# A change to a kernel

A Trainium2 kernel in raw Bass. Each change is traced through the code before it is run; then its result is given, and at the end why.

## The inputs

From the reference program:

~~~python
kernel_name = 'mk_cond_resid_d4_seqx_r4_9d0153'
~~~

The reference program's inputs, by name, type and shape:

~~~text
x: float32 [32, 64, 1024]
itok_B_78_3631: int32 [32]
itok_B_0_15: int32 [32]
itok_B_1_14: int32 [32]
itok_B_2_6: int32 [32]
L0_cond_log_dt: float32 [64]
L0_cond_C: float32 [64, 64, 2]
L0_cond_log_A_real: float32 [64, 64]
L0_cond_A_imag: float32 [64, 64]
L0_cond_D: float32 [64]
L1_cond_weight: float32 [16, 1024, 1024]
L2_cond_weight: float32 [16, 1024, 1024]
L3_cond_W_gate: float32 [2752, 1024]
L3_cond_W_up: float32 [2752, 1024]
L3_cond_W_down: float32 [1024, 2752]
L3_cond_A_gate: float32 [1, 16, 16, 1024]
L3_cond_B_gate: float32 [1, 16, 2752, 16]
L3_cond_A_up: float32 [1, 16, 16, 1024]
L3_cond_B_up: float32 [1, 16, 2752, 16]
L3_cond_A_down: float32 [1, 16, 16, 2752]
L3_cond_B_down: float32 [1, 16, 1024, 16]
~~~

## The kernel

This version passes the check below. Parts that the changes do not touch are left out, as marked.

~~~python
import math
from contextlib import ExitStack
import concourse.bass as bass
from concourse import mybir
F32 = mybir.dt.float32
F32R = mybir.dt.float32r
I32 = mybir.dt.int32
ALU = mybir.AluOpType
ACT = mybir.ActivationFunctionType
P = 128
B, H, L = 32, 64, 1024
LT = L // P
ROWS = B * H
NS = 64
KB = 32
KPAD = P + L
CH = 8
NCHUNK = H // CH
AHEAD = 2
TG = 2
RING = 4
PAIRS = CH // TG
assert PAIRS == RING == 4
WC = 4
WK = LT // 2
WN = L // 2
NPICK = 16
STEPS = (B + NPICK) // 2
SPARE = 3
assert STEPS <= B
FF = 2752
FT = -(-FF // P)
HALF = FF % P
TILE = 512
NTILE = ROWS // TILE
TB = TILE // H
R = 16
NST = 2
SEQ = B // NST
GR = 4
GS = SEQ // GR
GC = GS * H
KH = LT // 2
OPS_AT = 32768
ROWS_AT = OPS_AT + (18 * TILE + TILE) * 4
SPLIT = 8
GATHERED = SEQ * 3 * 16
TURN = 4
# ... lines 49 to 54 stand in the diff
B11, T2, B21, T1, T3, T4, B22 = range(7)
K0, K1 = S3, S4
HI = [6, 0, 8, 1, 12, 10, 4]
LO = [7, 3, 9, 2, 13, 11, 5]
CHUNK_HI = [6, 8, 0, 2]
CHUNK_LO = [7, 9, 1, 3]
P1, P6, P2, L11, P5, P7, P4, L21, L22, P3, L12 = range(1, 12)
USED = (P1, P6, P2, P5, P7, P4, P3)
V_U2, V_G0, V_SILU0, V_U4, V_U3, V_UP1, V_UP0, V_ACT0, V_RANK1, V_G1, V_SILU1, V_ACT1 = range(1, 13)
BANK_A, BANK_B, BANK_C, BANK_D, BANK_E, BANK_F, BANK_AD = range(7)
RANK_BANK = (1, 2)
PLACE_BANK, PLACE_REST = (6, 1), (4, 0)
SPANS = ((0, 3 * H), (5 * H, 8 * H), (2 * H, 6 * H))
TERMS_AT = (0, 4 * H, 7 * H)
TERMS = 11 * H
WHOLE_SPANS = ((0, 4 * H), (4 * H, 8 * H), (2 * H, 6 * H))
RANK_ROWS = (((0, 0, 48), (48, 0, 48), (96, 0, 32)),
             ((0, 80, 48), (48, 80, 48), (96, 96, 32)),
             ((0, 48, 32), (32, 48, 32), (64, 32, 64)))
RANK_LOADS = 16 * sum(len(pieces) for pieces in RANK_ROWS)
CHOSEN = (((0, 0, 48), (48, 64, 48), (96, 0, 32)),
          ((0, 16, 48), (48, 80, 48), (96, 32, 32)),
          ((0, 48, 16), (16, 0, 16), (32, 112, 16), (48, 64, 16), (64, 32, 32), (96, 0, 32)))
assert GC == 4 * H and 2 * GC == TILE and TERMS_AT[2] + GC == TERMS
GROUPS = 5
DOWN = ("d1", "d5", "l11", "d2", "d6", "l21", "d4", "d7", "l12", "d3", "l22")
SIDES = {p: GROUPS if p[0] == "d" else 2 for p in DOWN}
ROWS_OF = {p: GROUPS if p[0] == "d" else 1 for p in DOWN}
SIDE_AT = {p: sum(SIDES[q] for q in DOWN[:i]) for i, p in enumerate(DOWN)}
ROW_AT = {p: sum(ROWS_OF[q] for q in DOWN[:i]) for i, p in enumerate(DOWN)}
NSIDE, NROW = sum(SIDES.values()), sum(ROWS_OF.values())
PANELS = [(p, g) for p in DOWN for g in range(SIDES[p])]
ROW_END = [SIDE_AT[p] + (g if p[0] == "d" else 1) for p in DOWN for g in range(ROWS_OF[p])]
SIDE_FROM = {"d1": (0, 0), "d5": (1, 0), "d6": (0, 0), "d2": (0, 1), "d7": (1, 1), "d4": (1, 1), "d3": (0, 1)}
ROW_FROM = {"d1": (0, 0), "d5": (0, 0), "d6": (1, 1), "d2": (0, 1), "d7": (0, 0), "d4": (0, 1), "d3": (1, 1)}
QUARTER = {"l11": (0, 0), "l12": (0, 1), "l21": (1, 0), "l22": (1, 1)}
SUMMED_SIDE = ("d5", "d6", "d7", "d3")
SUMMED_ROW = ("d5", "d6", "d4", "d7")
RAWS = 3
BANKS = {"d1": 0, "d5": 4, "d2": 0, "l11": 0, "d6": 4, "d4": 0, "l21": 0, "d7": 4, "d3": 0, "l12": 0, "l22": 4}
NSUM, NTAKE = 4 * GROUPS, 14
AFTER_SHORT = tuple(SIDE_AT[p] for p in ("d2", "d4", "d3"))
def at_step(st, u, e):
    return u * 11 + (st * 11 * FT + e)
def emptied(st, u, v):
    return u * 12 + (st * 12 * FT + v)
def strips_done(st, u):
    return u * STRIPS + st * FT * STRIPS
def sides(st, n):
    return st * NSIDE + n
def row_panels(st, k):
    return st * NROW + k
def landed_in(st, n, per):
    return st * ((per + RAWS - 1 - n % RAWS) // RAWS) + n // RAWS + 1
def cut_count(st, u, i):
    return u * 7 + (st * 7 * FT + i + 1)
def ranks_in(st, u):
    return u * RANK_LOADS + (st * FT * RANK_LOADS + RANK_LOADS)
def acts_out(st, u):
    return u * 32 + (st * (FT + 1) * 32 + 32)
PI = float.fromhex("0x1.921fb4p+1")
TWO_PI = 2 * math.pi
TWO_PI_1 = 6.28125
TWO_PI_2 = TWO_PI - TWO_PI_1
LN2_1 = 0.693359375
LN2_2 = math.log(2) - LN2_1
MAGIC = 1.5 * 2 ** 23
def build(nc, ins, out):
    with ExitStack() as ctx:
        sem = lambda name: ctx.enter_context(nc.semaphore(name))
        def sb(stack, name, shape, dt=F32):
            return stack.enter_context(nc.sbuf_tensor(name, shape, dt))
        kpad = nc.dram_tensor("kpad", [H, KPAD], F32).ap()
        xs = nc.dram_tensor("kept_rows", [P, B, LT, H], F32).ap()
        acts = nc.dram_tensor("kept_acts", [NST, 2, FT, P, TILE], F32).ap()
        lora_a = nc.dram_tensor("picked_a", [NST, GR, P, 2, GS, LT * R], F32).ap()
        lora_ad = nc.dram_tensor("picked_ad", [NST, P, SEQ, FT, R], F32).ap()
        lora_b = nc.dram_tensor("picked_b", [NST, FT, P, 2, 2 * P], F32).ap()
        lora_bd = nc.dram_tensor("picked_bd", [NST, 2, 2, HALF, LT, P], F32).ap()
        Xs = ExitStack()
        X = sb(Xs, "X", [P, B + SPARE, LT, H])
        region = nc.sbuf_base
        REGION = 100 * 1024
        with ExitStack() as s:
            toep = sb(s, "toep", [P, RING, TG, L])
            u = sb(s, "u", [P, RING, TG, LT, B])
            urev = sb(s, "urev", [P, RING, TG, LT, B])
# ... lines 142 to 216 left out
        with placed(OPS_AT) as s:
# ... lines 218 to 222 left out
            rows = [sb(s, f"rows{k}", [P, KH, TILE], F32R) for k in range(14)]
# ... lines 224 to 279 left out
        ps = ctx.enter_context(nc.psum_tensor("ps", [P, 8, 512], F32))
# ... lines 281 to 293 left out
        u_in = [sem(f"u_in{i}") for i in range(RING)]
        toep_in = [sem(f"toep_in{i}") for i in range(RING)]
# ... lines 296 to 386 left out
        def bank(i):
            return ps[:, i, :]
        @block.sync
        def _(sp):
# ... lines 391 to 399 left out
            def load_toeplitz(g, i):
                base = kpad[bass.ds(g * TG, TG), 1:1 + L]
                src = bass.AP(tensor=base.tensor, offset=base.offset, ap=[[1, P], [KPAD, TG], [1, L]])
                sp.dma_start(toep[:, i], src).then_inc(toep_in[i], 16)
            def load_first_toeplitz():
                for e in range(TG):
                    base = kpad[e:e + 1, 1:1 + L]
                    src = bass.AP(tensor=base.tensor, offset=base.offset, ap=[[1, P], [KPAD, 1], [1, L]])
                    sp.dma_start(toep[:, 0, e:e + 1], src).then_inc(first_toep if e == 0 else toep_in[0], 16)
            def reload(c, k):
                q = c * PAIRS + k
                sp.wait_ge(conv_done, q - (RING - 1))
                if k == PAIRS:
                    sp.wait_ge(k_out, c * 16 + 32)
                load_toeplitz(q, k % RING)
                sp.wait_ge(x1_done, q - (RING - 1))
                load_inputs(q, k % RING)
            for q in range(RING):
# ... lines 418 to 426 left out
            for q in range(1, RING):
                load_toeplitz(q, q)
            with sp.Fori(0, NCHUNK - 1) as c:
                for k in range(PAIRS):
                    reload(c, RING + k)
            for k in range(RING, PAIRS):
# ... lines 433 to 463 left out
            def first_loads():
# ... lines 465 to 478 left out
                for k in range(2):
                    part = slice(k * SEQ, (k + 1) * SEQ)
# ... lines 481 to 503 left out
            def store_acts(st, u):
                rows = HALF if isinstance(u, int) and u == 0 else P
                for j, (act_, ready) in enumerate(((s0, V_ACT0), (s1, V_ACT1))):
                    sp.wait_ge(evict, emptied(st, u, ready))
                    sp.dma_start(acts[st, j, bass.ds(u, 1), 0:rows].rearrange("a p w -> (a p) w"),
                                 act_[0:rows]).then_inc(act_out, 16)
# ... lines 510 to 524 left out
            def load_side(st, n):
# ... lines 526 to 540 left out
                mine = slice(half * TILE, (half + 1) * TILE)
# ... lines 542 to 629 left out
            end = (NST - 1) * NTAKE
            sp.wait_ge(half_taken, 1)
            sp.dma_start(out[NTILE - 1, :, :, 0:2], resid[1][:, :, 0:2]).then_inc(last_out, 16)
            for ready, o in ((10, 2), (12, 4), (14, 6)):
                mine = slice(o, o + 2)
                sp.wait_ge(taken, end + ready)
# ... lines 636 to 638 left out
        def _(pool):
# ... lines 640 to 657 left out
            def gather_inner(st, s, units=slice(0, FT)):
# ... lines 659 to 663 left out
                ranks = slice(units.start * R, units.stop * R)
                pool.dma_start(lora_ad[st, :, s, units].rearrange("p u r -> p (u r)"),
                               ins["lora_ad"][one, :, ranks].rearrange("a p w -> (a p) w")).then_inc(landed(st, units), 16)
            def gather_outer(st, s, units=slice(0, FT)):
                one = picked(st, s)
                g, rows = s // GS, slice(s % GS * R, (s % GS + 1) * R)
                mine = slice(s % TB * R, (s % TB + 1) * R)
                pool.dma_start(lora_b[st, units, mine, s // TB],
                               ins["lora_b"][one, units].rearrange("a u r w -> (a u) r w")).then_inc(landed(st, units), 16)
                if units.stop == FT:
                    pool.dma_start(lora_bd[st, g // 2, g % 2, rows].rearrange("r o w -> r (o w)"),
# ... lines 675 to 679 left out
            def store(st, ready, j, half):
                pool.wait_ge(taken, st * NTAKE + ready)
                mine = slice(4 * half, 4 * half + 4)
                pool.dma_start(out[2 * st + j, :, :, mine], resid[j][:, :, mine]).then_inc(y_out, 16)
            def load_residual(tile):
                pool.wait_ge(x_saved[tile // 2], 16)
                for part in range(4):
                    mine = slice(2 * part, 2 * part + 2)
# ... lines 688 to 695 left out
            def down_loads(st):
                for ended, tile, part in ((4, 0, None), (7, 1, None), (9, None, 0), (11, None, 1), (13, None, 2), (16, None, 3)):
                    if part is not None and st:
                        continue
# ... lines 700 to 704 left out
            for s in range(SEQ // 2):
                gather_inner(0, s, slice(0, SPLIT))
# ... lines 707 to 724 left out
            for s in range(SEQ // 2, SEQ):
                gather_inner(0, s, slice(0, SPLIT))
            for s in range(SEQ):
                pool.wait_ge(conv_done, 2 * s + 1)
                gather_outer(0, s, slice(0, SPLIT))
# ... lines 730 to 750 left out
            for s in range(SEQ):
                gather_inner(0, s, slice(SPLIT, FT))
                gather_outer(0, s, slice(SPLIT, FT))
# ... lines 754 to 769 left out
        def _(act):
# ... lines 771 to 780 left out
            def kernel_out(c):
# ... lines 782 to 784 left out
                nc.scalar.activation(ksb[:], ps[0:KB, KBANK, 0:CH * KB].rearrange("a (c b) -> a c b", c=CH),
# ... lines 786 to 805 left out
            def step_rows_hi(seqs, g, half):
                act.wait_ge(chunk_done, g * WC + (2 * half + 2))
                mine = slice(half * WK, (half + 1) * WK)
# ... lines 809 to 860 left out
            def operand_hi(i, src):
                copy(rows[HI[i]][:], src).then_inc(bop_hi, 1)
            def rows_hi_of(i, j, half):
                copy(by_rows(rows[HI[i]][:]), rows_in(0, j, half)).then_inc(bop_hi, 1)
            def blocks_hi_of(i, j, half):
                for k in range(KH):
                    b0 = j * TB
                    copy(rows[HI[i]][:, k].rearrange("p (b h) -> p b h", h=H),
# ... lines 869 to 874 left out
            def projection_hi(st, g, half):
# ... lines 876 to 883 left out
                mine = slice(half * KH, (half + 1) * KH)
# ... lines 885 to 901 left out
            def ranks_placed(st, j):
                act.wait_ge(placed_done, st * 2 + j + 1)
                ends = 3 * H
                copy(tm[:, j, :, 0:2 * TERMS_AT[1]].rearrange("p c (k w) -> p c k w", k=2)[:, :, :, 0:ends],
                     ps[:, PLACE_BANK[j]:PLACE_BANK[j] + 2, 0:2 * ends].rearrange("p c (k w) -> p c k w", k=2))
# ... lines 907 to 918 left out
            def hi(st, u, i):
# ... lines 920 to 923 left out
                else:
                    k = (S1, S2, S3, S4).index(i)
                    first = isinstance(u, int) and u == 1
                    act.wait_ge(sums, u * 4 + (st * 4 * (FT - 1) - 4 + ((1, 2, 3, 4) if first else (1, 3, 2, 4))[k]))
# ... lines 928 to 1035 left out
            def first_carry(st):
# ... lines 1037 to 1039 left out
                copy(carry, ps[:, 0:4]).then_inc(carried, 1)
# ... lines 1041 to 1134 left out
        def _(dve):
# ... lines 1136 to 1155 left out
            V.memset(tick[:, 0:1], 0.0).then_inc(conv_free, RING)
# ... lines 1157 to 1213 left out
            def add_conv(c, i):
# ... lines 1215 to 1217 left out
                V.tensor_tensor(out=mi, in0=bank(i % RING).rearrange("p (e w) -> p e w", e=2),
                                in1=lmask[:].rearrange("p l b -> p (l b)").unsqueeze(1)
                                .to_broadcast([P, 2, LT * B]), op=ALU.mult).then_inc(conv_free, 1)
                dve.wait_ge(conv_free, q + (RING + 1))
                V.tensor_tensor(out=X[:, 0:B].rearrange("p b l h -> p h l b")[:, bass.ds(c * CH + 2 * i, 2)],
                                in0=masked[:, i % 2], in1=u[:, i % RING],
# ... lines 1224 to 1237 left out
            half, whole = ex[:, 10:12], ex[:, 4:6]
# ... lines 1239 to 1247 left out
            turn_op(V.tensor_scalar(whole, half, 1 / TWO_PI, None, ALU.mult))
# ... lines 1249 to 1255 left out
            turn_op(V.tensor_scalar(whole, whole, MAGIC, -MAGIC, ALU.add, ALU.add))
# ... lines 1257 to 1259 left out
            turn_op(V.scalar_tensor_tensor(out=ex[:, 8:10], in0=whole, scalar=-TWO_PI_1, in1=half,
# ... lines 1261 to 1264 left out
            turn_op(V.scalar_tensor_tensor(out=ex[:, 8:10], in0=whole, scalar=-TWO_PI_2, in1=ex[:, 8:10],
# ... lines 1266 to 1431 left out
            def add_last_conv():
                i = PAIRS - 1
                chan = (NCHUNK - 1) * CH + 2 * i
                for n, (e, first, end) in enumerate(((0, 0, LT), (1, 0, WK), (1, WK, LT))):
                    if first:
# ... lines 1437 to 1439 left out
                    done = ps[:, LAST_BANKS[n], 0:LT * B].rearrange("p (l b) -> p l b", l=LT)[:, first:end]
                    V.tensor_tensor(out=masked[:, i % 2, e, first:end], in0=done, in1=lmask[:, first:end],
                                    op=ALU.mult).then_inc(part_masked, 1)
                    dve.wait_ge(part_masked, n + 1)
                    V.tensor_tensor(out=X[:, 0:B].rearrange("p b l h -> p h l b")[:, chan + e, first:end],
                                    in0=masked[:, i % 2, e, first:end], in1=u[:, i % RING, e, first:end],
                                    op=ALU.add).then_inc(x1_done if first else early_rows, 1)
# ... lines 1447 to 1450 left out
            def step_rows_lo(both, g, half):
                lts = slice(half * WK, (half + 1) * WK)
                for k, seq in enumerate(both):
                    dve.wait_ge(rows_hi, g * 4 + (2 * half + k + 1))
                    mine = slice(k * H, (k + 1) * H)
# ... lines 1456 to 1458 left out
            def turned_rows(seq, k, at, n):
                rows = X[:, bass.ds(seq, 1), at * WK:(at + n) * WK].rearrange("p a l h -> p (a l) h")
                return V.tensor_tensor(out=rows, in0=ps[:, TURN + at:TURN + at + n].rearrange(
                    "p c (l w) -> p (c l) w", w=2 * H)[:, :, k * H:(k + 1) * H], in1=rows, op=ALU.add)
# ... lines 1463 to 1519 left out
            def rows_lo_of(i, j, half, count):
                dve.wait_ge(bop_hi, count)
                sub(by_rows(rows[LO[i]][:]), rows_in(j, half), by_rows(rows[HI[i]][:]).bitcast(F32)).then_inc(bop_lo, 1)
            def block_lo_of(i, j, half, k, count):
                dve.wait_ge(bop_hi, count)
                b0 = j * TB
                one = lambda place: rows[place][:, k].rearrange("p (b h) -> p b h", h=H)
                sub(one(LO[i]), X[:, b0:b0 + TB, half * KH + k], one(HI[i]).bitcast(F32)).then_inc(bop_lo, 1)
            def operand_lo(i, src, count):
                dve.wait_ge(bop_hi, count)
                sub(rows[LO[i]][:], src, rows[HI[i]][:].bitcast(F32)).then_inc(bop_lo, 1)
# ... lines 1531 to 1534 left out
            def projection_lo(st, g, half):
# ... lines 1536 to 1538 left out
                mine = slice(half * KH, (half + 1) * KH)
# ... lines 1540 to 1556 left out
            def ranks_lo(st, u):
                dve.wait_ge(lt_hi, u + (st * FT + 1))
                ends, rest = slice(96, P), slice(HALF, P)
                sub(lt[ends, 0:2], lraw[ends, 0:2], lt[ends, 0:2].bitcast(F32))
# ... lines 1561 to 1633 left out
            def half_unit(st):
                top, low = slice(0, HALF), slice(HALF, P)
# ... lines 1636 to 1749 left out
            def take(st, p, half, j, blocks=range(4)):
                o0, n = blocks[0], len(blocks)
                base = BANKS[p] + o0
                rows = resid[j][:, :, 4 * half + o0:4 * half + o0 + n]
                add(rows, ps[:, base:base + n].rearrange("p o (b h) -> p b o h", h=H), rows).then_inc(taken, 1)
            def add_carry(st, p, ready):
                dve.wait_ge(carried, 3 * st + ready)
                add(carry, ps[:, BANKS[p]:BANKS[p] + 4], carry).then_inc(carried, 1)
            def take_carry(st, ready, half, j):
                dve.wait_ge(carried, 3 * st + ready)
                rows = resid[j][:, :, 4 * half:4 * half + 4]
                add(rows, carry.rearrange("p o (b h) -> p b o h", h=H), rows).then_inc(taken, 1)
# ... lines 1762 to 1800 left out
            def take_first_half(st):
# ... lines 1802 to 1804 left out
                rows = resid[1][:, :, 0:2]
                add(rows, ps[:, base:base + 2].rearrange("p o (b h) -> p b o h", h=H), rows).then_inc(half_taken, 1)
# ... lines 1807 to 1867 left out
            def down_ranks(st):
                blocks = mask[HALF:P, 0:GC]
                dve.wait_ge(ad_done, strips_done(st, FT))
                for j in range(2):
                    for g in range(2):
                        cols = slice(g * GC, (g + 1) * GC)
                        ins_ = mul(tmp[HALF:P, j, cols], ps[g * HALF:(g + 1) * HALF, BANK_AD + j, cols], blocks)
                    ins_.then_inc(td_part, 1)
            dve.wait_ge(w_lo, base * WC + WC)
            group_lo_of(0)
            group_lo_of(1)
            add_last_half(last, 0, base - 1)
            block_lo_of(B11, 0, 0, 0, 1)
            add_last_half(last, 1, base - 1)
            dve.wait_ge(step_added, base + 2)
            V.memset(tick[:, 6:7], 0.0).then_inc(rows_done, 1)
            for k in range(1, KH):
                block_lo_of(B11, 0, 0, k, k + 1)
            for k in range(KH):
                block_lo_of(B21, 0, 1, k, KH + k + 1)
            half_unit_lo(0)
            group_lo_of(2)
            sub(by_rows(rraw[HI[T2]][:]), rows_in(1, 0), rows_in(0, 0)).then_inc(t_raw, 1)
            rows_lo_of(B22, 1, 1, 9)
            group_lo_of(3)
            operand_lo(T1, rraw[HI[T2]][:], 10)
            dve.wait_ge(mask_set, 4)
            for st in range(NST):
                if st:
                    dve.wait_ge(cleared, 2 * st + 2)
                ranks_part(st, 0)
                if st == 0:
                    dve.wait_ge(t_raw, 1)
                    sub(by_rows(rraw[LO[T2]][:]), rows_in(1, 1), by_rows(rraw[HI[T2]][:])).then_inc(t_raw, 1)
                    sub(by_rows(rraw[LO[T3]][:]), rows_in(1, 1), rows_in(1, 0)).then_inc(t3_raw, 1)
                    dve.wait_ge(t_raw, 2)
                    sub(by_rows(rraw[LO[T4]][:]), rows_in(0, 1), by_rows(rraw[LO[T2]][:])).then_inc(t4_raw, 1)
                    dve.wait_ge(t4_raw, 1)
                ranks_part(st, 1)
                ranks_cut(st, 0)
                ranks_cut(st, 1)
                ranks_lo(st, 0)
                if st == 0:
                    dve.wait_ge(x_saved[1], 16)
                lo(st, 1, A11)
                half_unit(st)
                with dve.Fori(2, FT - 1) as one:
                    unit(st, one)
                last_unit(st)
                for n in range(2, NSIDE):
                    whole = n < NSIDE - 1 and n + 1 not in AFTER_SHORT
                    if whole:
                        add_side(st, n + 1)
                    if st == NST - 1 and n == NSIDE - 1:
                        take_first_half(st)
                    panel_lo(st, n)
                    if whole:
                        add_row(st, n + 1)
                    if n + 2 in AFTER_SHORT:
                        add_side(st, n + 2)
                        add_row(st, n + 2)
                    if n == 3:
                        down_ranks(st)
                    take_product(st, n)
                    if st == 0:
                        new_rows_lo(n)
                if st == 0:
                    last_rows_lo()
                else:
                    take_last(st)
        @block.tensor
        def _(pe):
            mm = nc.tensor.matmul
            def kernels(c):
                pe.wait_ge(ge_ready, c + 1)
                if not isinstance(c, int) or c > 0:
                    pe.wait_ge(k_copied, c)
                for h in range(CH):
                    last = mm(ps[0:KB, KBANK, h * KB:(h + 1) * KB], lhsT=ge[:, h, KB:2 * KB],
                              rhs=ge[:, h, 0:KB], start=True, stop=True)
                last.then_inc(kmm_done, 1)
            def convolve(c, i, first=False):
                pe.wait_ge(u_in[i % RING], (c * (PAIRS // RING) + (i // RING + 1)) * 32)
                if first:
                    pe.wait_ge(first_toep, 16)
                else:
                    pe.wait_ge(toep_in[i % RING], (c * (PAIRS // RING) + (i // RING + 1)) * 16)
                pe.wait_ge(conv_free, c * PAIRS + (i + 1))
                for e in range(TG):
# ... lines 1957 to 1967 stand in the diff
            kernels(1)
            for i in range(1, PAIRS):
                convolve(0, i)
            kernels(AHEAD)
            with pe.Fori(1, NCHUNK - AHEAD) as c:
                for i in range(PAIRS):
                    convolve(c, i)
                kernels(c + AHEAD)
            def convolve_last(c, i):
                pe.wait_ge(u_in[i % RING], (c * (PAIRS // RING) + (i // RING + 1)) * 32)
                pe.wait_ge(toep_in[i % RING], (c * (PAIRS // RING) + (i // RING + 1)) * 16)
                pe.wait_ge(conv_free, c * PAIRS + (i + 1))
                for n, (e, first, end) in enumerate(((0, 0, LT), (1, 0, WK), (1, WK, LT))):
                    rows = urev[:, i % RING, e].rearrange("p l b -> p (l b)")
                    to = ps[:, LAST_BANKS[n], 0:LT * B]
                    for d in range(end):
                        l = max(first, d)
                        last = mm(to[:, l * B:end * B], lhsT=toep[:, i % RING, e, d * P:(d + 1) * P],
                                  rhs=rows[:, (l - d) * B:(end - d) * B], start=d == 0, stop=d == end - 1)
                    last.then_inc(conv_done if first else last_parts, 1)
            for c in range(NCHUNK - AHEAD, NCHUNK):
                for i in range(PAIRS):
                    if c == NCHUNK - 1 and i == PAIRS - 1:
                        convolve_last(c, i)
                    else:
                        convolve(c, i)
            def chunk(g, c, blocks=range(WK)):
                half, o = c // 2, c % 2
                if blocks[0] == 0:
                    pe.wait_ge(w_lo, g * WC + (c + 1 + WC))
                for k in blocks:
                    at = half * WK + k
                    first, end = at == 0, at == LT - 1
                    mm(bank(o), lhsT=rh[:, at], rhs=wh[c][:, k], start=first, stop=False)
                    mm(bank(o), lhsT=rh[:, at], rhs=wl[c][:, k], start=False, stop=False)
                    last = mm(bank(o), lhsT=rl[:, at], rhs=wh[c][:, k], start=False, stop=end)
                if blocks[-1] == WK - 1:
                    last.then_inc(chunk_done, 1)
            def turn_half(o):
                for k in range(WK):
                    last = nc.tensor.transpose(ps[:, TURN + o, k * P:(k + 1) * P],
                                               prod[:, (o * WK + k) * P:(o * WK + k + 1) * P], ident[:])
                return last
            def turn_product(g):
                pe.wait_ge(prod_copied, g * 2 + 5)
                pe.wait_ge(step_added, g + 2)
                turn_half(0)
                turn_half(1).then_inc(turned, 1)
            def first_chunks():
                for o in range(2):
                    pe.wait_ge(w_hi, o + 1)
                    pe.wait_ge(rows_hi, 2)
                    for k in range(WK):
                        mm(bank(o), lhsT=rh[:, k], rhs=wh[o][:, k], start=k == 0, stop=False)
                for o in range(2):
                    pe.wait_ge(w_lo, WC + o + 1)
                    for k in range(WK):
                        mm(bank(o), lhsT=rh[:, k], rhs=wl[o][:, k], start=False, stop=False)
                    pe.wait_ge(rows_cut, 4)
                    for k in range(WK):
                        last = mm(bank(o), lhsT=rl[:, k], rhs=wh[o][:, k], start=False, stop=False)
                    last.then_inc(chunk_done, 1)
                pe.wait_ge(rows_cut, 6)
                chunk(0, 2)
                chunk(0, 3)
            def high_rows_chunk(g):
                pe.wait_ge(w_lo, g * WC + (1 + WC))
                pe.wait_ge(rows_hi, g * 4 + 2)
                for k in range(WK):
                    mm(bank(0), lhsT=rh[:, k], rhs=wh[0][:, k], start=k == 0, stop=False)
                    mm(bank(0), lhsT=rh[:, k], rhs=wl[0][:, k], start=False, stop=False)
                pe.wait_ge(rows_cut, g * 4 + 4)
                for k in range(WK):
                    last = mm(bank(0), lhsT=rl[:, k], rhs=wh[0][:, k], start=False, stop=False)
                last.then_inc(chunk_done, 1)
            def picked_step(g, first=False, last=False):
                pe.wait_ge(prod_copied, g * 2 + 2)
                if first:
                    high_rows_chunk(g)
                else:
                    pe.wait_ge(rows_cut, g * 4 + 4)
                    chunk(g, 0)
                if not first:
# ... lines 2051 to 2066 left out
            for layer in range(2):
# ... lines 2068 to 2072 left out
                if layer:
                    picked_step(base, first=True)
# ... lines 2075 to 2078 left out
            def three(to, wh, wl, mh, ml, start, stop):
                mm(to, lhsT=wh, rhs=mh, start=start, stop=False)
                mm(to, lhsT=wh, rhs=ml, start=False, stop=False)
                return mm(to, lhsT=wl, rhs=mh, start=False, stop=stop)
            def row_blocks(to, hi, lo, i, start=False, stop=False, some=range(KH)):
                for k in some:
                    cols = slice(k * P, (k + 1) * P)
                    last = three(to, hi[:, cols], lo[:, cols], rows[HI[i]][:, k], rows[LO[i]][:, k],
# ... lines 2087 to 2090 left out
            def rank_block(g, hi, lo, half, i, k, start=False, stop=False):
                cols = slice(g % 2 * GC, (g % 2 + 1) * GC)
                at = half * KH + k
                return three(ps[:, RANK_BANK[g // 2], cols], hi[:, at], lo[:, at], rows[HI[i]][:, k, cols],
                             rows[LO[i]][:, k, cols], start and g % 2 == 0, stop and g % 2 == 1)
# ... lines 2096 to 2108 left out
            def first_rows():
                def both(first, half, i, k, start=False, stop=False):
                    for g in (first, first + 1):
# ... lines 2112 to 2141 left out
            def place_ranks(st, j):
# ... lines 2143 to 2146 left out
                ends, rest = 3 * H, 6 * H
                for c in range(2):
                    src = thl[j][:, c]
                    mm(ps[:, PLACE_BANK[j] + c, 0:ends], lhsT=sel[0], rhs=src[:, SPANS[0][0]:SPANS[0][1]], start=True, stop=True)
                    mm(ps[:, PLACE_BANK[j] + c, ends:rest], lhsT=sel[1], rhs=src[:, SPANS[1][0]:SPANS[1][1]], start=True, stop=True)
                    last = mm(ps[:, PLACE_REST[j], c * GC:(c + 1) * GC], lhsT=sel[2], rhs=src[:, SPANS[2][0]:SPANS[2][1]],
                              start=True, stop=True)
                last.then_inc(placed_done, 1)
            def add_ranks(to, c, j, stop, start=False):
                for k, (a, b) in enumerate(WHOLE_SPANS if start else SPANS):
                    at = TERMS_AT[k] - SPANS[k][0]
                    last = mm(ps[:, to, a:b], lhsT=lt[:, k, j, c], rhs=tm[:, j, c, at + a:at + b],
# ... lines 2159 to 2184 left out
            def project_down(st, u):
                pe.wait_ge(ad_hi, u + (st * FT + 1))
                pe.wait_ge(act_hi, u * 2 + (st * 2 * FT + 2))
                first = isinstance(u, int) and u == 0
                end = isinstance(u, int) and u == FT - 1
                for j in range(2):
                    for t in range(STRIPS):
                        s0 = j * TB + 2 * t
                        cols = slice(0, TILE) if first else slice(t * P, (t + 1) * P)
                        last = mm(ps[t * SW:(t + 1) * SW, BANK_AD + j, cols],
                                  lhsT=adt[:, s0:s0 + 2].rearrange("p s r -> p (s r)"),
                                  rhs=act_in[:, j, cols], start=first, stop=end)
                        if j == 1:
                            last.then_inc(ad_done, 1)
            def unit(st, u):
                first = isinstance(u, int)
                pe.wait_ge(op_lo, cut_count(st, u, A11))
                if not first:
# ... lines 2203 to 2205 left out
                if first and st == 0:
                    pe.wait_ge(bop_lo, 11)
                if not first:
# ... lines 2209 to 2216 left out
                pe.wait_ge(evict, emptied(st, u - 1, V_ACT1 if first else V_UP1))
# ... lines 2218 to 2220 left out
                if first and st == 0:
                    pe.wait_ge(bop_lo, 12)
                if not first:
# ... lines 2224 to 2226 left out
                if first:
                    pe.wait_ge(bop_lo, 13 if st == 0 else 20)
                if not first:
# ... lines 2230 to 2238 left out
            def side_by_rows(p, n, k, pair, o, start=False, stop=False):
                block = slice(pair * TILE + o * P, pair * TILE + (o + 1) * P)
                mine = slice(pair * TILE, (pair + 1) * TILE)
# ... lines 2242 to 2257 left out
            def quarter(st, p, stop):
                n, k = SIDE_AT[p], ROW_AT[p]
                cut_panel(st, n, k)
                for g in range(2):
                    cols = slice(g * GC, (g + 1) * GC)
                    for o in range(4):
                        block = slice(g * TILE + o * P, g * TILE + (o + 1) * P)
                        last = three(ps[:, BANKS[p] + o, cols], wdh[:, n % 2, block], wdl[:, n % 2, block],
                                     th[k % 2][:, cols], tl[k % 2][:, cols], g == 0, False)
                last.then_inc(panel_done, 1)
                pe.wait_ge(side_lo, sides(st, n + 2))
                for o in range(4):
                    block = slice(o * P, (o + 1) * P)
# ... lines 2271 to 2308 left out
def kernel(**inputs):
# ... lines 2310 to 2322 left out
    last = np.concatenate([wgu[-1, 0, :, :, :HALF], wgu[-1, 1, :, :, :HALF]], axis=-1)
    quarters = wgu[:-1].reshape(FT - 1, 2, P, 2, KH * P).transpose(0, 1, 3, 2, 4)
    wd = np.pad(f["L3_W_down"], ((0, 0), (0, pad))).reshape(LT, P, FT, P).transpose(2, 3, 0, 1)
    first = lambda a, axis: np.roll(a, 1, axis=axis)
# ... lines 2327 to 2331 left out
    arrays = {
# ... lines 2333 to 2345 left out
        "lora_ad": first(lad, 2).reshape(16, P, FT * R),
        "lora_b": first(lora_b, 1).reshape(16, FT, R, 2 * P),
# ... lines 2348 to 2358 left out
~~~

## The check

Each version is built for the chip and then run in the instruction-level simulator with its race detector on. The run must end, and the outputs must be finite and agree with the reference within bounds. A version can fail by a data race, a semaphore race, a deadlock, NaN or inf, wrong values, a read of memory that it has not written, or a refusal by the build. The simulator fills memory that was never written with NaN and refuses most reads of bytes that still belong to an earlier tile. The race detector takes semaphore waits and drains, with what follows from them, as order. Queue order serves between TensorE's matmuls and transposes, except in the row-tile case below; on another engine it does not order a compute instruction's write after an earlier compute instruction's read, whatever the distance. It also counts as data races, when nothing orders them, two engines on one PSUM bank and 32-partition quadrant, reads included; two matmuls from different row tiles of one tiling mode into one bank and quadrant; and two Pool instructions in which different Q7 cores both read or both write the same 16 partitions, the cores being counted from each operand's start partition. A wait on an engine's compute instruction covers its earlier compute instructions. Most reads of SBUF or PSUM bytes last written under another tensor's name are refused, padding included.

## Change 1, to the kernel above

~~~diff
--- before.py
+++ after.py
@@ -49,6 +49,7 @@
 LAST_BANKS = (3, 4, 5)
 STRIPS = 4
 SW = P // STRIPS
+PARTS = (((0, 1, 2, 3, 4), (5, 6, 7)), ((1, 2, 3, 4), (0, 5, 6, 7)))
 CHUNK_LINKS = 11
 assert HALF == P // 2 and ROWS_AT == (B + SPARE) * LT * H * 4
 A11, S2, A12, S1, S3, A22, S4 = range(7)
@@ -1957,11 +1958,20 @@
                     if first and e == 1:
                         pe.wait_ge(toep_in[0], 16)
                     rows = urev[:, i % RING, e].rearrange("p l b -> p (l b)")
-                    for d in range(LT):
+                    whole, strips = PARTS[e]
+                    order = whole + strips if e == 0 else strips + whole
+                    for d in order:
                         n = (LT - d) * B
-                        last = mm(ps[:, i % RING, (e + 1) * LT * B - n:(e + 1) * LT * B],
-                                  lhsT=toep[:, i % RING, e, d * P:(d + 1) * P], rhs=rows[:, 0:n],
-                                  start=d == 0, stop=d == LT - 1)
+                        cols = slice((e + 1) * LT * B - n, (e + 1) * LT * B)
+                        first, end = d == order[0], d == order[-1]
+                        if d in whole:
+                            last = mm(ps[:, i % RING, cols], lhsT=toep[:, i % RING, e, d * P:(d + 1) * P],
+                                      rhs=rows[:, 0:n], start=first, stop=end)
+                            continue
+                        for t in range(STRIPS):
+                            mm(ps[t * SW:(t + 1) * SW, i % RING, cols],
+                               lhsT=toep[:, i % RING, e, d * P + t * SW:d * P + (t + 1) * SW],
+                               rhs=rows[:, 0:n], start=first, stop=end)
                 last.then_inc(conv_done, 1)
             kernels(0)
             convolve(0, 0, first=True)
~~~

### Trace

1. The hunks in order.
Hunk 1 adds the constant `PARTS`, two pairs of tuples of diagonal indices, placed after `STRIPS` and `SW`; it touches no memory.
Hunk 2 rewrites the inner loop of `convolve` on the TensorE queue. It changes the order of d. Some diagonals become four matmuls with 32 stationary columns each, written to PSUM partitions `t * SW:(t + 1) * SW` of bank `i % RING`. The start and stop flags become the names `first, end`. Operands stay `toep` and `urev`; `conv_done` is still incremented on `last`.

2. Hunk 1 values. P = 128 and STRIPS = 4, so SW = 32. LT = 1024/128 = 8. `PARTS[0]` is (0,1,2,3,4) and (5,6,7); `PARTS[1]` is (1,2,3,4) and (0,5,6,7). Each pair covers 0..7 once, so no diagonal is lost or doubled.

3. Columns and accumulation for e = 0. The order is 0,1,2,3,4,5,6,7. At d = 0, n = 8*32 = 256 and cols is 0:256, whole array, start=True. At d = 4, n = 128 and cols is 128:256. At d = 5, n = 96 and cols is 160:256, in four strips with start=False. At d = 7, n = 32 and cols is 224:256 with stop=True.
Question: do the strips add onto the whole-array results? The d = 0 matmul set the bits of columns 0:256 on all four quadrants, and each strip writes one quadrant's columns, so they accumulate. Output partition 32t+r takes stationary column `d * P + 32t + r`, which is the same product as before.

4. Accumulation for e = 1. The order is 0,5,6,7,1,2,3,4. At d = 0 four strips write cols 256:512 with start=True, one per quadrant. The Trainium skill's page on PSUM says a start clears the bits of the whole 2 KiB bank on the quadrants written, not the data. So the e = 0 bits go, but e = 0 has no matmul left, and its data stays. All 256 columns of e = 1 get their bits set in every quadrant before d = 5 adds. The last diagonal, d = 4, is whole, cols 384:512, stop=True. Sums are right.

5. Operand legality and collisions. A strip has K = 128 on partitions 0:128 of both operands and M = 32, with output start 0, 32, 64 or 96, which are legal column tile positions. N is at most 256, inside one bank. Do two strips collide? They use all row groups, differ in column tile, and write different quadrants; the forbidden case is different row tiles in one bank and quadrant. A whole matmul next to a strip has the same full row span, and TensorE queue order serves. This closes.

6. The completion increment. `last` is assigned only in the whole branch. For e = 1 the final instruction is d = 4, whole, so `last.then_inc(conv_done, 1)` sits on the last matmul issued. Matmuls complete in program order, so the strips before it are covered. `add_conv` still sees one increment per (c, i).

7. The names. `first` is already the parameter in `def convolve(c, i, first=False)`, and the new line assigns `first, end = d == order[0], d == order[-1]`. Does anything read the parameter after that assignment? Two lines do: `if first:` before the e loop, which is unaffected, and `if first and e == 1:` with `pe.wait_ge(toep_in[0], 16)` inside the e loop.
Run `convolve(0, 0, first=True)`. Before the loop, first is True, so PE waits `first_toep` at 16 and does not take the `else` wait on `toep_in[0]`. At e = 0 the guard is False because e is 0. The d loop sets first True at d = 0, then False at d = 1..7. On leaving, first is False. At e = 1 the guard evaluates `False and True`, so the wait on `toep_in[0]` is never issued.

8. What that wait covered. `load_first_toeplitz` issues two DMAs: e = 0 into `toep[:, 0, 0:1]` incrementing `first_toep`, and e = 1 into `toep[:, 0, 1:2]` with `.then_inc(first_toep if e == 0 else toep_in[0], 16)`. The e = 1 matmuls read `toep[:, 0, 1, ...]`, starting with the strip at d = 0, t = 0. Their only Toeplitz wait now is `first_toep` at 16.
Could another wait order them? `u_in[0]` at 32 counts input loads. `conv_free` at 1 is met by the VectorE memset `V.memset(tick[:, 0:1], 0.0).then_inc(conv_free, RING)`, which is unrelated to this DMA. `kernels(0)` waits `ge_ready` only. Does the first DMA's completion imply the second's? It is issued earlier, and the Trainium skill's page on DMA says two DMAs are not ordered even on one queue; only the full completion semaphore shows landing. Nothing orders the e = 1 write before the read.

9. Other calls. For `convolve(0, 1)` and later calls first is False on entry, so the `else` wait runs: `toep_in[1]` at 16, and for c = 1, i = 0 `toep_in[0]` at 32. Both e halves arrive under one DMA there, so these are ordered. At e = 1 first is False either way, so no spurious wait appears. `convolve_last` has its own names and is untouched.
The left-out lines around the first call of `load_first_toeplitz` could not add a PE wait, since the body of `convolve` from its waits to the e = 1 matmuls is printed.

10. Weighing. The layout, flags, tile positions and increment hold. The shadowed `first` drops the wait of `toep_in[0]` in the very first convolution, leaving a DMA write and PE reads of `toep[:, 0, 1]` unordered on every schedule. Depending on timing the read may also see bytes not yet written, but the missing order is certain and the race detector meets it with those first e = 1 matmuls. The forecast is a data race.

Verdict before the run: it fails with a data race (chance of passing: 3 in 100).

### Result

The version failed with a data race.

~~~text
RaceCondition: Single-core race (core 0)
READ(toep) without proper synchronization with prior op WRITE(toep) that updates toep_in0 to 16, but this READ only waited on toep_in0 >= 0. The prior op is SDMA packets on HWDGE queue of SP (qSPDynamicHW) engines 0,1,2,3,4,5,6,7,8,9,10,11,12,13,14,15 (#17 on engine 0).
Prior Instruction I-98 :  SP DMACopy out=[dt.float32@toep_set+1024:[[8192, 128], [1, 1024]]] in=[dt.float32@kpad_set+1153:[[1, 128], [1, 1024]]] queue=qSPDynamicHW mode=Copy oob_is_err=True cce_op=AluOpType.bypass single_packet=False ant_dge_precooked=True  update:S[toep_in0]+=16
Current Instruction I-7636 :  PE Matmult out=[dt.float32@ps_set+256:[[4096, 32], [1, 256]]] in=[dt.float32@urev_set+256:[[2048, 128], [1, 256]], dt.float32@toep_set+1024:[[8192, 128], [1, 32]]] start_tensor_calc=True stop_tensor_calc=False tile_size=(128, 32) tile_position=(0, 0) 
~~~

## Trying a fix

Step 7 of the trace found this fault. The read in I-7636, the first e = 1 strip at `tile_position=(0, 0)`, waited on `toep_in0 >= 0` because the rebound `first` skips the wait for 16. Separate names for the matmul flags restore it.

~~~diff
--- before.py
+++ after.py
@@ -1964,13 +1964,13 @@
                         n = (LT - d) * B
                         cols = slice((e + 1) * LT * B - n, (e + 1) * LT * B)
-                        first, end = d == order[0], d == order[-1]
+                        start, stop = d == order[0], d == order[-1]
                         if d in whole:
                             last = mm(ps[:, i % RING, cols], lhsT=toep[:, i % RING, e, d * P:(d + 1) * P],
-                                      rhs=rows[:, 0:n], start=first, stop=end)
+                                      rhs=rows[:, 0:n], start=start, stop=stop)
                             continue
                         for t in range(STRIPS):
                             mm(ps[t * SW:(t + 1) * SW, i % RING, cols],
                                lhsT=toep[:, i % RING, e, d * P + t * SW:d * P + (t + 1) * SW],
-                               rhs=rows[:, 0:n], start=first, stop=end)
+                               rhs=rows[:, 0:n], start=start, stop=stop)
                 last.then_inc(conv_done, 1)
             kernels(0)
~~~

The parameter `first` now keeps its value through the e loop, so the first convolution waits for `toep_in[0]` at 16 before its e = 1 strips read `toep`. The matmul flags have the same values under new names, and no count changes. The remaining risk is a fault that this race hid, in the strips' accumulation or in the order of strips and whole matmuls in one bank; steps 3 to 6 argue against it. Chance of passing: 90 in 100.

The patched version passed the check.

The run confirms that the separate names `start` and `stop` cure the fault: the first convolution again waits for its e = 1 Toeplitz load, and the check reports no second fault. It does not test each hunk alone, and the patched version was not run on a chip. Nothing of the change is given up: the strips and the new order of d stay, and the restored wait is the kernel's own.

## Why change 1 failed

The rule that decides the case is the Trainium skill's DMA page: that a DMA's data has landed is shown by its own full completion semaphore, not by that of an earlier DMA of the same queue. Before the change, `start=d == 0, stop=d == LT - 1` bound no name, so the parameter `first` still held at e = 1 and the wait was issued. A chip could read stale `toep` bytes and convolve wrongly (not run).

The trace in hindsight. The forecast was right. Step 7 decided it, by asking what reads the parameter after the assignment; step 8 then named the lost DMA order, and even the strip at which the race was reported. The patched version keeps the strips, the e = 1 order and the increment on the last whole matmul, so its pass bears out steps 3 to 6 in the simulator; this settles nothing about the chip. Step 7 miscounts in one place: of its two lines only `if first and e == 1:` reads the name after the assignment, since `if first:` runs before it; the conclusion does not depend on this. Step 10's remark on unwritten bytes was an aside, and no run shows it. Step 9 set the call of `load_first_toeplitz` aside as left out, and rested rightly on the printed body of `convolve`.

To carry over. When an edit introduces a local name inside a loop in a kernel-building function, check whether the function already holds a value under that name that is read later, such as a parameter that guards a wait on a later trip of an enclosing loop, and run by hand a call that uses it to see that each wait is still issued.
